# A change to a kernel

A Trainium2 kernel in raw Bass. Each change is traced through the code before it is run; then its result is given, and at the end why.

## The inputs

From the reference program:

~~~python
kernel_name = 'mk_xattn_ffn_d1_seqx_r4_61f9c6'
~~~

The reference program's inputs, by name, type and shape:

~~~text
x: float32 [4, 1024, 256]
ctx_1024: float32 [4, 77, 256]
L0_xattn_Wq: float32 [256, 256]
L0_xattn_bq: float32 [256]
L0_xattn_Wk: float32 [256, 256]
L0_xattn_bk: float32 [256]
L0_xattn_Wv: float32 [256, 256]
L0_xattn_bv: float32 [256]
L0_xattn_Wo: float32 [256, 256]
L0_xattn_bo: float32 [256]
L0_ffn_w_fc: float32 [1024, 256]
L0_ffn_b_fc: float32 [1024]
L0_ffn_w_proj: float32 [256, 1024]
L0_ffn_b_proj: float32 [256]
~~~

## The kernel

This version passes the check below. Parts that the changes do not touch are left out, as marked.

~~~python
from contextlib import ExitStack
import concourse.bass as bass
from concourse import mybir
ALU = mybir.AluOpType
ACT = mybir.ActivationFunctionType
AX = mybir.AxisListType
F32 = mybir.dt.float32
BF16 = mybir.dt.bfloat16
I32 = mybir.dt.int32
P = 128
T = 512
S = T // P
# ... lines 13 to 19 left out
        self.i, self.off = i, off
# ... lines 21 to 29 left out
    def at(self, d):
        return Tile(self.i, self.off + d)
# ... lines 32 to 34 left out
        self.b2, self.b1, self.a1, self.a2 = n >= 2, n >= 1, n < last, n < last - 1
tile = Tile
def wait(eng, sem, value):
    if isinstance(value, int) and value <= 0:
        return
    eng.wait_ge(sem, value)
def wait_apart(eng, sem, value, passed):
    wait(eng, sem, value)
    if not isinstance(value, int):
        eng.sem_inc(passed, 1)
# ... lines 45 to 47 left out
def add_magic(v, mag):
    vb, mb = by_block(v, mag)
    return vb, vb, mb, ALU.add
def sub_magic(v, mag, dst):
    vb, mb = by_block(v, mag)
    return dst.rearrange("p (b k) -> p b k", k=32), vb, mb, ALU.subtract
def xattn_ffn(nc, x, ctx_in, Wq, bq, Wk, bk, Wv, bv, Wo, bo, w_fc, b_fc, w_proj, b_proj, out):
    B, SEQ, D = x.shape
    KEYS = ctx_in.shape[1]
    H, DH = 16, 16
    HID = w_fc.shape[0]
    KC = D // P
    G = 2
    PAIRS = H // 2
    MAIN = 64
    SLOT = 16
    KP = MAIN + SLOT
    REST = KEYS - MAIN
    MC = HID // P
    NT = B * SEQ // T
    NB = D // 32
    assert (D, H * DH, T * 2, KC, MC) == (256, D, SEQ, 2, 8) and 0 < REST <= SLOT
    x_t = x.rearrange("b s d -> (b s) d").rearrange("(t p s) d -> t p s d", p=P, s=S)
    out_t = out.rearrange("b s d -> (b s) d").rearrange("(t p s) d -> t p s d", p=P, s=S)
    ctx_rows = ctx_in.rearrange("b k d -> (b k) d")
    CR = B * KEYS
    CONSTS = 11
    es = ExitStack()
    with es:
        def sb(name, shape, dt=F32):
            return es.enter_context(nc.sbuf_tensor(name, shape, dt))
        def sem(name):
            return es.enter_context(nc.semaphore(name))
        ident = sb("ident", [P, P])
# ... lines 82 to 85 left out
        b_qk = sb("b_qk", [P, 2, G])
# ... lines 87 to 89 left out
        head_mask = sb("head_mask", [P, 8], BF16)
        kblk = sb("kblk", [P, B, G, 4, 2 * KEYS], BF16)
        k_all = sb("k_all", [98, B, PAIRS, 2 * KP], BF16)
        k_rest = sb("k_rest", [98, PAIRS, 2 * SLOT], BF16)
        move = sb("move", [P, 4, 5 * 32], BF16)
        v_main = sb("v_main", [P, B, D])
        v_rest = sb("v_rest", [P, B, D])
        v_st = sb("v_st", [P, G, 2 * P])
        pair_head = sb("pair_head", [P, 2])
        parity = sb("parity", [P, 2])
        one_main = sb("one_main", [P, 2 * DH])
        one_rest = sb("one_rest", [P, P])
        one_row = sb("one_row", [1, P])
        bv_row = sb("bv_row", [1, D])
        stage_b = sb("stage_b", [P, MC * D + 2 * HID])
        wf_nat, wp_nat = stage_b[:, 0:MC * D], stage_b[:, MC * D:]
        hq = stage_b[:, :].bitcast(BF16).rearrange("p (u m n) -> p u m n", u=2, n=T)
        stage_c = sb("stage_c", [P, 4 * 2 * D])
        w_nat = stage_c[:, :].rearrange("p (w o d) -> p w o d", w=4, o=2)
        wf_q = stage_c[:, :].bitcast(BF16)[:, 0:MC * D]
        wp_q = stage_c[:, :].bitcast(BF16)[:, MC * D:]
        wf_mag = sb("wf_mag", [P, MC * D // 32])
        wfT = sb("wfT", [P, KC, MC, P], BF16)
        wpT = sb("wpT", [P, MC, D], BF16)
        neg_wsum = sb("neg_wsum", [P, D], BF16)
        x_in = sb("x_in", [P, 2, S, D])
        x_bo = sb("x_bo", [P, 2, S, D])
        stats1 = sb("stats1", [P, S, 6])
        mv1 = sb("mv1", [P, S, 2])
        rstd1 = sb("rstd1", [P, S])
        bias1 = sb("bias1", [P, S])
        stage_a = sb("stage_a", [P, 2 * MC * T])
        stack = stage_a[:, 0:PAIRS * T].bitcast(BF16).rearrange("p (u j n) -> p u j n", u=2, n=T)
# ... lines 123 to 137 stand in the diff
        q_lo = sb("q_lo", [P, G, T], BF16)
        neg_max = sb("neg_max", [P, S, H], BF16)
        maxT = sb("maxT", [H, T], BF16)
# ... lines 141 to 146 stand in the diff
        bias2 = sb("bias2", [P, S])
        xn2 = sb("xn2", [P, S * D])
        mag2 = sb("mag2", [P, S * NB])
        xq = sb("xq", [P, S * D], BF16)
        xqT = sb("xqT", [P, KC, NT * T], BF16)
# ... lines 152 to 156 left out
        ps = es.enter_context(nc.psum_tensor("ps", [P, 8, 512], F32))
        ps_bf = ps[:, :, :].rearrange("p b n -> p (b n)").bitcast(BF16).rearrange("p (b n) -> p b n", b=8)
        s_w = [sem(f"{n}_loaded") for n in ("wk", "wv", "wq", "wo")]
        s_ctx, s_bqk, s_bv, s_bias, s_wf, s_wp = (sem(f"{n}_loaded") for n in ("ctx", "bias_qk", "bias_v", "bias", "wf", "wp"))
        s_x = [sem(f"x_loaded{u}") for u in range(2)]
        s_qst = [sem(f"q_stacked{u}") for u in range(2)]
        s_mst = [sem(f"max_stacked{u}") for u in range(2)]
        s_vst = [sem(f"v_placed{g}") for g in range(G)]
        s_out = [sem(f"out_stored{u}") for u in range(2)]
        s_past_act = sem("waits_past_act")
        s_past_dve, s_past_sp = sem("waits_past_dve"), sem("waits_past_sp")
        s_eye = sem("eye_made")
        s_const = sem("constants_made")
        s_one = sem("ones_made")
        s_tw = sem("w_transposed")
        s_tc = sem("ctx_transposed")
        s_cw = sem("wT_copied")
        s_cc = sem("ctxT_copied")
        s_sel = sem("max_rows_made")
        s_mv = sem("move_made")
        s_cv = sem("ctx_for_v_ready")
# ... lines 178 to 180 left out
        s_k = sem("k_done")
        s_v = sem("v_done")
        s_khi = sem("k_hi_ready")
        s_klo = sem("k_lo_ready")
        s_kblk = sem("kblk_ready")
        s_vn = sem("v_nat_ready")
        s_wq = sem("weights_quantised")
        s_wqs = sem("weight_quant_step")
# ... lines 189 to 199 left out
        s_qlo = sem("q_lo_ready")
# ... lines 201 to 226 left out
        s_mb = sem("mag_hid_ready")
        s_addp = sem("hq_by_pool_ready")
        s_addd = sem("hq_by_dve_ready")
        s_f2 = sem("ffn2_done")
# ... lines 231 to 236 stand in the diff
        def load_x(act, t):
            wait_apart(act, s_xn1, t.n - 1, s_past_act)
            wait_apart(act, s_xb, t.n - 1, s_past_act)
            act.dma_start(x_in[:, t.u, :, :], x_t[t.n, :, :, :]).then_inc(s_x[t.u], 16)
        def load_v(sp, b, g):
            for n, v in enumerate((v_main, v_rest)):
                sp.dma_start(v_st[:, g, n * P:(n + 1) * P], v[:, b, g * P:(g + 1) * P]).then_inc(s_vst[g], 16)
        def stack_q(sp, t):
            wait_apart(sp, s_sa, 10 * (t.n - 1), s_past_sp)
            for r, (q, ready) in enumerate(((q_hi, s_qhi), (q_lo, s_qlo), (q_hi, s_qhi))):
                if r < 2:
                    wait_apart(sp, ready, 2 * t.n + 2, s_past_sp)
                for jj in range(4):
                    sp.dma_start(stack[32 * r:32 * r + 32, t.u, jj:PAIRS:4, :],
                                 q[32 * jj:32 * jj + 32, :, :]).then_inc(s_qst[t.u], 16)
        def stack_max(sp, t):
            wait_apart(sp, s_mTc, t.n + 1, s_past_sp)
            sp.dma_start(stack[96:98, t.u, :, :], maxT[:, :]).then_inc(s_mst[t.u], 16)
        QDMA, MDMA = 12 * 16, 16
        def sp_step(sp, t):
            near = Near(t, NT - 1)
            if near.a1:
                stack_q(sp, t.at(1))
            if near.a1 and t.u == 1:
                wait_apart(sp, s_pv, 10 * t.n + 5, s_past_sp)
                load_v(sp, t.pair + 1, 0)
            if near.a1:
                stack_max(sp, t.at(1))
            if near.a1 and t.u == 1:
                wait_apart(sp, s_pv, 10 * t.n + 10, s_past_sp)
# ... lines 267 to 288 left out
        def pe_ffn2(pe, t, s):
# ... lines 290 to 295 left out
            dst = ps[:, 6 + s // 2, (s % 2) * D:(s % 2) * D + D]
# ... lines 297 to 301 left out
        def pe_step2(pe, t):
# ... lines 303 to 313 left out
            if not near.b1:
                wait(pe, s_xqTc, NT)
            if near.a1:
                pe_magic(pe, t.at(1))
        def phase2_tensor(pe):
            t, last = Tile(0, 0), Tile(0, NT - 1)
            pe.wait_ge(s_exp, 10 * NT)
            pe.wait_ge(s_wc, 2)
            pe_ffn1(pe, t, 0, 2)
            pe.wait_ge(s_att, 2 * NT)
            pe_ffn1(pe, t, 2, 4)
            pe.wait_ge(s_x1, NT - 1)
# ... lines 326 to 333 left out
            pe.wait_ge(s_xqTc, NT - 1)
            pe_magic(pe, t)
            pe.wait_ge(s_x1, NT)
# ... lines 337 to 340 left out
        def act_gelu(act, t, lo, hi):
            for m in range(lo, hi):
# ... lines 343 to 347 left out
                nc.scalar.activation(hid[:, t.u, m, :], ps[:, m % 4, :], ACT.Gelu, bias=b_hid[:, m:m + 1]).then_inc(s_gelu, 1)
        def act_pow(act, t):
            wait(act, s_pt, 3 * t.n + 3)
            wait(act, s_mr, t.n)
            nc.scalar.activation(pow_all[:, :, :].rearrange("p s (b q) -> p s b q", q=4),
                                 pow_tok[:, :].rearrange("p (s b) -> p s b", s=S).unsqueeze(3).to_broadcast([P, S, 32, 4]), ACT.Copy).then_inc(s_pa, 1)
        def act_mag(act, t):
            wait(act, s_mr, t.n + 1)
            wait(act, s_f2, t.n - 1)
            nc.scalar.activation(mag_hid[:, t.u, :], ps[:, 5, :], ACT.Copy).then_inc(s_mb, 1)
# ... lines 358 to 369 left out
        def phase2_scalar(act):
# ... lines 371 to 373 left out
            act.wait_ge(s_pv, 10 * NT)
# ... lines 375 to 398 left out
        def quantise_hid(eng, engine, t, lo, hi, done):
            wait(eng, s_mb, t.n + 1)
            wait(eng, s_f2, t.n - 1)
            engine.tensor_tensor(hq[:, t.u, lo:hi, :], hid[:, t.u, lo:hi, :],
                                 mag_hid[:, t.u, :].unsqueeze(1).to_broadcast([P, hi - lo, T]), ALU.add).then_inc(done, 1)
        def dve_y(dve, t):
# ... lines 405 to 407 left out
            nc.vector.tensor_tensor(y[:, t.u, :, :].rearrange("p s d -> p (s d)"),
                                    ps[:, 6:8, :].rearrange("p b n -> p (b n)"),
                                    x1[:, bass.ds(t.n * (S * D), S * D)], ALU.add).then_inc(s_y, 1)
# ... lines 411 to 435 left out
        def pool_x1b(pool, t):
            nc.gpsimd.tensor_tensor(x1[:, bass.ds(t.n * (S * D), S * D)].rearrange("p (s d) -> p s d", d=D),
                                    x1[:, bass.ds(t.n * (S * D), S * D)].rearrange("p (s d) -> p s d", d=D),
                                    bp_all[:, :].unsqueeze(1).to_broadcast([P, S, D]), ALU.add).then_inc(s_x1b, 1)
        def pool_step2(pool, t):
            for lo, hi in BY_POOL if Near(t, NT - 1).a1 else LAST_BY_POOL:
                quantise_hid(pool, nc.gpsimd, t, lo, hi, s_addp)
            if not Near(t, NT - 1).b2:
                pool_x1b(pool, Tile(0, NT - 2 + t.off))
        def phase2_sync(sp):
            with sp.Fori(0, NT // 2) as i:
                for off in range(2):
                    t = tile(i, off)
                    wait_apart(sp, s_y, t.n + 1, s_past_sp)
                    sp.dma_start(out_t[t.n, :, :, :], y[:, t.u, :, :]).then_inc(s_out[t.u], 16)
            for u in range(2):
                sp.wait_ge(s_out[u], 16 * (NT // 2 + 1))
        def steps(eng, step):
            step(eng, Tile(0, 0))
            step(eng, Tile(0, 1))
            with eng.Fori(0, NT // 2 - 2) as i:
                step(eng, Tile(i, 2))
                step(eng, Tile(i, 3))
            step(eng, Tile(0, NT - 2))
            step(eng, Tile(0, NT - 1))
# ... lines 461 to 472 stand in the diff
                    sp.dma_start(b_qk[:, n, g:g + 1], b[g * P:(g + 1) * P].rearrange("(p o) -> p o", o=1)).then_inc(s_bqk, 16)
            load_w(1, Wv)
            sp.dma_start(bv_row[:, :], bv.rearrange("(o d) -> o d", o=1)).then_inc(s_bv, 16)
            sp.dma_start(x_in[:, 1, :, :], x_t[1, :, :, :]).then_inc(s_x[1], 16)
            load_w(3, Wo)
            sp.dma_start(bo_all[:, :], bo.partition_broadcast(P)).then_inc(s_bias, 16)
            sp.dma_start(wf_nat[:, :], w_fc.rearrange("(p m) d -> p (m d)", m=MC)).then_inc(s_wf, 16)
            sp.dma_start(wp_nat[:, :].rearrange("p (o n) -> p o n", o=2),
                         w_proj.rearrange("(o p) n -> p o n", p=P)).then_inc(s_wp, 16)
            sp.dma_start(bp_all[:, :], b_proj.partition_broadcast(P)).then_inc(s_bias, 16)
            sp.dma_start(b_hid[:, :], b_fc.rearrange("(p m) -> p m", m=MC)).then_inc(s_bias, 16)
            for u in range(2):
# ... lines 485 to 491 stand in the diff
            wait(pool, step, 3 * t.n + 3)
            wait(pool, s_xn1 if mv is mv1 else s_xn2, t.n)
            nc.gpsimd.tensor_tensor(dst[:, :], mv[:, :, 1], neg_half[:, :], ALU.pow).then_inc(done, 1)
            wait(pool, done, 2 * t.n + 1)
            nc.gpsimd.tensor_tensor(bias[:, :], mv[:, :, 0], dst[:, :], ALU.mult).then_inc(done, 1)
        def add_bo(pool, t):
            wait(pool, s_x[t.u], 16 * (t.pair + 1))
            wait(pool, s_x1, t.n - 1)
            nc.gpsimd.tensor_tensor(x_bo[:, t.u, :, :], x_in[:, t.u, :, :],
                                    bo_all[:, :].unsqueeze(1).to_broadcast([P, S, D]), ALU.add).then_inc(s_xb, 1)
        def pool_xq(pool, t):
            wait(pool, s_qt2, 5 * t.n + 4)
# ... lines 504 to 509 stand in the diff
                rstd(pool, t.at(2), mv1, rstd1, bias1, s_ln1, s_rs1)
            if near.b2:
                pool_xq(pool, t.at(-2))
# ... lines 513 to 518 stand in the diff
        def _(pool):
            g = nc.gpsimd
            g.memset(ident[:, :], 0.0).then_inc(s_eye, 1)
            g.memset(ident_bf[:, :], 0.0).then_inc(s_eye, 1)
            g.memset(magic_eye[:, :], 0.0).then_inc(s_eye, 1)
            g.memset(neg_half[:, :], -0.5).then_inc(s_const, 1)
            for n, (m, v) in enumerate(((ident, 1.0), (ident_bf, 1.0), (magic_eye, MAGIC_BF))):
# ... lines 526 to 528 left out
            g.memset(head_mask[:, :], 1.0).then_inc(s_const, 1)
            g.memset(one_rest[:, :], 1.0).then_inc(s_const, 1)
            pool.wait_ge(s_const, 3)
            g.affine_select(out=head_mask[:, :], in_=head_mask[:, :], compare_op=ALU.is_ge, fill=0.0, base=0,
                            pattern=[[-DH, 8]], channel_multiplier=1).then_inc(s_const, 1)
            rest = one_rest[:, :].rearrange("p (j c) -> p j c", c=2 * DH)
# ... lines 535 to 537 left out
            g.affine_select(out=head_mask[:, :], in_=head_mask[:, :], compare_op=ALU.is_ge, fill=0.0, base=DH - 1,
                            pattern=[[DH, 8]], channel_multiplier=-1).then_inc(s_const, 1)
            g.affine_select(out=rest, in_=rest, compare_op=ALU.is_ge, fill=0.0, base=2 * REST - 1,
                            pattern=[[2 * SLOT, 4], [0, 2 * DH]], channel_multiplier=-1).then_inc(s_const, 1)
            g.memset(move[:, :, :], 0.0).then_inc(s_const, 1)
            g.memset(ctx_rest[:, :, :, :], 0.0).then_inc(s_const, 1)
# ... lines 544 to 546 left out
            g.memset(k_all[:, :, :, 2 * KEYS:].rearrange("p b j k -> p (b j) k"), 0.0).then_inc(s_const, 1)
            pool.wait_ge(s_const, CONSTS)
            rstd(pool, first, mv1, rstd1, bias1, s_ln1, s_rs1)
            rstd(pool, first.next, mv1, rstd1, bias1, s_ln1, s_rs1)
            pool.wait_ge(s_bias, 16 * 3)
            add_bo(pool, first)
            steps(pool, pool_step)
            last = Tile(0, NT - 1)
# ... lines 555 to 558 left out
        def pe_xT(pe, t):
            wait(pe, s_xn1, t.n + 1)
            wait(pe, s_qlo, 2 * t.n)
            wait(pe, s_x1, t.n - 2)
            for k in range(KC):
                for s in range(S):
                    i = nc.tensor.transpose(ps[:, MI + k, s * P:(s + 1) * P], xn1[:, s, k * P:(k + 1) * P], ident[:, :])
                i.then_inc(s_xT, 1)
        def pe_q(pe, t, g, k):
            wait(pe, s_xTc, 2 * t.n + 2)
            i = nc.tensor.matmul(ps[:, MI + g, :], wT[:, 2, k, g * P:(g + 1) * P], xnT[:, k, :],
                                 start=(k == 0), stop=(k == KC - 1))
            if k == KC - 1:
                i.then_inc(s_q, 1)
        def pe_q_but_last(pe, t):
            for g, k in ((0, 0), (0, 1), (1, 0)):
                pe_q(pe, t, g, k)
        def pe_max_scores(pe, t, n):
# ... lines 577 to 583 stand in the diff
                wait(pe, s_xqTc, t.n - 3)
            nc.tensor.matmul(ps[:, SB0 + f, 0:4 * KEYS], q_hi[:, g, s * P:(s + 1) * P],
                             kblk[:, t.pair, g, 2 * f:2 * f + 2, 0:2 * KEYS], start=True, stop=True).then_inc(s_sb, 1)
        def pe_maxT(pe, t):
# ... lines 588 to 591 left out
        def pe_scores(pe, t, n):
# ... lines 593 to 598 left out
            if j == 0:
                for jj in range(4):
                    i = nc.tensor.matmul(ps[32 * jj:32 * jj + 32, SA0 + n % 2, :], k_rest[:, 4 * g + jj, :],
                                         stack[0:98, t.u, 4 * g + jj, :], start=True, stop=True)
            else:
                i = nc.tensor.matmul(ps[:, SA0 + n % 2, :], k_all[0:98, t.pair, 4 * g + j - 1, 0:2 * MAIN],
                                     stack[0:98, t.u, 4 * g + j - 1, :], start=True, stop=True)
            i.then_inc(s_sa, 1)
        def pe_pv(pe, t, n, ones):
            g, j = n // 5, n % 5
            if j == 0:
                if not ones:
# ... lines 611 to 623 left out
        def pe_wo(pe, t, s, q_read=0):
            if s == 0:
                wait(pe, s_att, 2 * t.n + 2)
                wait(pe, s_qlo, q_read)
# ... lines 628 to 633 left out
        def pe_xqT(pe, t, mx_read):
            wait(pe, s_xq, t.n + 1)
            wait(pe, s_mx, mx_read)
            for k in range(KC):
                for s in range(S):
                    i = nc.tensor.transpose(ps_bf[:, SB0 + 1, k * T + s * P:k * T + (s + 1) * P],
                                            xq[:, s * D + k * P:s * D + (k + 1) * P], ident_bf[:, :])
            i.then_inc(s_xqT, 1)
        def pe_ffn_weights(pe, n):
            pe.wait_ge(s_wq, n + 1)
            pe.wait_ge(s_mTc, NT)
            pe.wait_ge(s_xqTc, NT - 3 + n)
            for f in range(2):
                if n:
                    pe.wait_ge(s_wc, 2)
                for m in range(8):
                    if n == 0:
                        src = wf_q.rearrange("p (m d) -> p m d", m=MC)[:, m, f * P:(f + 1) * P]
                    else:
                        src = wp_q.rearrange("p (o r m) -> p o m r", o=2, m=MC)[:, m % 2, 4 * f + m // 2, :]
                    i = nc.tensor.transpose(ps_bf[:, SB0 + f, m * P:(m + 1) * P], src, ident_bf[:, :])
                i.then_inc(s_wt, 1)
        def pe_step(pe, t):
            near = Near(t, NT - 1)
# ... lines 658 to 660 left out
            def max_units(*units):
                if near.a1:
                    for unit in units:
                        pe_max_scores(pe, t.at(1), unit)
            def products(n, between=()):
                pe_pv(pe, t, n, 0)
# ... lines 667 to 672 stand in the diff
            if not near.a1:
                pe_ffn_weights(pe, 0)
            products(0)
# ... lines 676 to 684 left out
            products(4)
            scores(6)
            max_units(4, 5)
# ... lines 688 to 694 stand in the diff
            scores(7)
            products(5)
            max_units(8, 9)
# ... lines 698 to 703 stand in the diff
            scores(9)
            products(7)
            products(8)
            if near.a1:
                pe_maxT(pe, t.at(1))
            products(9)
            if near.b2:
                pe_xqT(pe, t.at(-2), 16 * (t.n + 2) if near.a1 else 16 * NT)
            if not near.a1:
                pe_ffn_weights(pe, 1)
            if near.a2:
                pe_q_but_last(pe, t.at(2))
        def pe_wT(pe, n, bank, read):
            pe.wait_ge(s_w[n], 16)
            wait(pe, s_cw, read)
            for k in range(KC):
                for o in range(2):
                    i = nc.tensor.transpose(ps[:, bank, (2 * k + o) * P:(2 * k + o + 1) * P],
                                            w_nat[:, n, o, k * P:(k + 1) * P], ident[:, :])
            i.then_inc(s_tw, 1)
        def pe_move_k(pe, j):
            g, jj = j // 4, j % 4
            wait(pe, s_kall, 2 * (j - 1))
# ... lines 727 to 735 stand in the diff
            i.then_inc(s_v, 1)
        @block.tensor
        def _(pe):
            pe.wait_ge(s_eye, 6)
            pe.wait_ge(s_ctx, 32)
            for k in range(KC):
                for c in range(3):
                    r = min(P, CR - c * P)
# ... lines 744 to 749 stand in the diff
                for k in range(KC):
# ... lines 751 to 786 stand in the diff
            wait(act, s_q, 2 * t.n)
            wait(act, s_xT, 2 * t.n + k + 1)
            nc.scalar.activation(xnT[:, k, :], ps[:, MI + k, :], ACT.Copy).then_inc(s_xTc, 1)
        def act_qhi(act, t, g):
            wait(act, s_q, 2 * t.n + g + 1)
            if g == 0:
                wait(act, s_sb, 16 * t.n)
                prev_stacked(act, t)
            nc.scalar.activation(q_hi[:, g, :], ps[:, MI + g, :], ACT.Identity,
                                 bias=b_qk[:, 0, g:g + 1]).then_inc(s_qhi, 1)
        def prev_stacked(eng, t):
            if isinstance(t.n, int) and t.n == 0:
# ... lines 799 to 801 left out
        def act_maxT(act, t):
            wait(act, s_mT, t.n + 1)
            if not (isinstance(t.n, int) and t.n == 0):
                wait(act, s_mst[1 - t.u], MDMA * (t.pair + t.u))
            nc.scalar.activation(maxT[:, :], ps_bf[0:H, SB0, 0:T], ACT.Copy).then_inc(s_mTc, 1)
        def act_exp(act, t, n):
            wait(act, s_sa, 10 * t.n + n + 1)
            wait(act, s_pv, 10 * t.n + n - 4)
            nc.scalar.activation(prob[:, n % 5, :], ps[:, SA0 + n % 2, :], ACT.Exp, scale=DH ** -0.5).then_inc(s_exp, 1)
        def act_rsum(act, t, g):
            wait(act, s_pv, 10 * t.n + 5 * (g + 1))
            wait(act, s_rsum, 2 * t.n + g)
            nc.scalar.activation(ln_sum[:, :], ps[:, PVV + 1, :], ACT.Ln).then_inc(s_ln, 1)
# ... lines 815 to 817 left out
        def act_xqT(act, t):
            wait(act, s_xqT, t.n + 1)
            nc.scalar.activation(xqT[:, :, bass.ds(t.n * T, T)], ps_bf[:, SB0 + 1, :].rearrange("p (k n) -> p k n", k=KC),
                                 ACT.Copy).then_inc(s_xqTc, 1)
        def act_xn1(act, t, s):
            if s == 0:
                wait(act, s_rs1, 2 * t.n + 2)
                wait(act, s_xT, 2 * t.n)
            i = nc.scalar.activation(xn1[:, s, :], x_in[:, t.u, s, :], ACT.Identity, bias=bias1[:, s:s + 1],
                                     scale=rstd1[:, s:s + 1])
            if s == S - 1:
                i.then_inc(s_xn1, 1)
        def act_xn2(act, t, s):
# ... lines 831 to 833 left out
            i = nc.scalar.activation(xn2[:, s * D:(s + 1) * D], x1[:, bass.ds(t.n * (S * D) + s * D, D)], ACT.Identity,
                                     bias=bias2[:, s:s + 1], scale=rstd2[:, s:s + 1])
            if s == S - 1:
# ... lines 837 to 842 stand in the diff
                dst = wpT[:, 4 * f:4 * (f + 1), :] if n else wfT[:, f, :, :]
                nc.scalar.activation(dst.rearrange("p a b -> p (a b)"), ps_bf[:, SB0 + f, :], ACT.Copy).then_inc(s_wc, 1)
        def act_step(act, t):
            near = Near(t, NT - 1)
# ... lines 847 to 850 left out
            if near.a1:
                act_qhi(act, t.at(1), 0)
                act_qhi(act, t.at(1), 1)
            if near.b2:
                act_xn2(act, t.at(-2), 0)
            if not near.a1:
# ... lines 857 to 862 stand in the diff
                    act_rsum(act, t, 0)
                    if near.a1 and t.u == 1:
                        act_k_rest(act, t.pair + 1)
                    if near.a2:
                        for s in range(S):
                            act_xn1(act, t.at(2), s)
                if near.a2 and n == 8:
                    for k in range(KC):
                        act_xT(act, t.at(2), k)
            if near.a1:
                act_maxT(act, t.at(1))
            act_rsum(act, t, 1)
            if near.b2:
                act_xqT(act, t.at(-2))
            if not near.a1:
                act_ffn_weights(act, 1)
# ... lines 879 to 888 stand in the diff
                act.wait_ge(s_tc, k + 1)
                nc.scalar.activation(ctxT[:, k, :], ps[:, 4 + k, 0:CR], ACT.Copy).then_inc(s_cc, 1)
            def act_wT(n, made):
                act.wait_ge(s_tw, made)
# ... lines 893 to 927 stand in the diff
                for i in range(2):
                    nc.scalar.activation(k_all[0:96, :, j, i:2 * KEYS:2],
# ... lines 930 to 938 stand in the diff
        def dve_stats(dve, t, src, st, mv, step):
            wait_apart(dve, s_rs1 if mv is mv1 else s_rs2, 2 * t.n, s_past_dve)
            for s in range(S):
                i = nc.vector.bn_stats(st[:, s, :], src(s))
# ... lines 943 to 948 left out
            nc.vector.tensor_scalar(mv[:, :, 0], mv[:, :, 0], -1.0, None, ALU.mult)
            nc.vector.tensor_scalar(mv[:, :, 1], mv[:, :, 1], EPS, None, ALU.add).then_inc(step, 1)
        def dve_ln1_stats(dve, t):
            wait(dve, s_x[t.u], 16 * (t.pair + 1))
            dve_stats(dve, t, lambda s: x_in[:, t.u, s, :], stats1, mv1, s_ln1)
        def dve_x1(dve, t):
            wait(dve, s_wo, t.n + 1)
            wait(dve, s_xb, t.n + 1)
            nc.vector.tensor_tensor(x1[:, bass.ds(t.n * (S * D), S * D)],
                                    ps[:, MI:MI + 2, :].rearrange("p b n -> p (b n)"),
                                    x_bo[:, t.u, :, :].rearrange("p s d -> p (s d)"), ALU.add).then_inc(s_x1, 1)
        def dve_ln2_stats(dve, t):
            wait_apart(dve, s_x1, t.n + 1, s_past_dve)
            dve_stats(dve, t, lambda s: x1[:, bass.ds(t.n * (S * D) + s * D, D)], stats2, mv2, s_ln2)
# ... lines 963 to 966 left out
        def magic(dve, v, mag, step, base):
            nc.vector.tensor_reduce(mag, v.rearrange("p (b k) -> p b k", k=32), AX.X, ALU.max,
                                    apply_absolute_value=True).then_inc(step, 1)
            wait(dve, step, base + 1)
            nc.vector.tensor_scalar(mag, mag, TINY, None, ALU.max).then_inc(step, 1)
            wait(dve, step, base + 2)
            nc.vector.tensor_scalar(mag.bitcast(I32), mag.bitcast(I32), EXP_MASK, None, ALU.bitwise_and).then_inc(step, 1)
            wait(dve, step, base + 3)
            nc.vector.tensor_scalar(mag, mag, MAGIC, None, ALU.mult).then_inc(step, 1)
        def dve_qlo(dve, t):
            for g in range(G):
# ... lines 978 to 980 left out
                nc.vector.scalar_tensor_tensor(q_lo[:, g, :], ps[:, MI + g, :], b_qk[:, 0, g:g + 1], q_hi[:, g, :],
                                               ALU.add, ALU.subtract).then_inc(s_qlo, 1)
        def dve_max(dve, t, n):
            s, g, f = n // 4, n // 2 % 2, n % 2
            wait(dve, s_sb, 16 * t.n + n + 1)
            if n == 0:
                wait(dve, s_mT, t.n)
            h = 8 * g + 4 * f
            nc.vector.tensor_reduce(neg_max[:, s, :].rearrange("p (i j) -> p j i", i=2)[:, h // 2:h // 2 + 2, :],
                                    ps[:, SB0 + f, 0:4 * KEYS].rearrange("p (j k i) -> p j i k", j=2, i=2),
                                    AX.X, ALU.max, negate=True).then_inc(s_mx, 1)
        def dve_attn(dve, t, g):
# ... lines 993 to 998 stand in the diff
                dve_qlo(dve, t.at(1))
                for m in range(4):
# ... lines 1001 to 1021 stand in the diff
                for m in range(8, 16):
                    dve_max(dve, t.at(1), m)
            if near.b1:
# ... lines 1025 to 1047 stand in the diff
            dve.wait_ge(s_one, 2)
            nc.vector.tensor_copy(one_main[:, :].rearrange("p (i d) -> p i d", i=2),
                                  parity[:, :].unsqueeze(2).to_broadcast([P, 2, DH])).then_inc(s_one, 1)
            rest = one_rest[:, :].rearrange("p (j i d) -> p j i d", i=2, d=DH)
            nc.vector.tensor_tensor(rest, rest, parity[:, :].unsqueeze(1).unsqueeze(3).to_broadcast([P, 4, 2, DH]),
                                    ALU.mult).then_inc(s_one, 1)
            eyes = ident_bf[:, :].rearrange("p (j c) -> p j c", j=4)
# ... lines 1055 to 1094 stand in the diff
        "L0_xattn_Wo", "L0_xattn_bo", "L0_ffn_w_fc", "L0_ffn_b_fc", "L0_ffn_w_proj", "L0_ffn_b_proj"]
def kernel(**inputs):
    import numpy as _np
    import concourse.bacc as _bacc
# ... lines 1099 to 1102 left out
    for name in _INS:
        a = _np.ascontiguousarray(inputs[name])
        arrays[f"in_{name}_dram"] = a
        args.append(nc.dram_tensor(f"in_{name}_dram", a.shape, _mybir.dt.from_np(a.dtype), kind="ExternalInput").ap())
# ... lines 1107 to 1110 left out
~~~

## The check

Each version is built for the chip and then run in the instruction-level simulator with its race detector on. The run must end, and the outputs must be finite and agree with the reference within bounds. A version can fail by a data race, a semaphore race, a deadlock, NaN or inf, wrong values, a read of memory that it has not written, or a refusal by the build. The simulator fills memory that was never written with NaN and refuses most reads of bytes that still belong to an earlier tile. The race detector takes semaphore waits and drains, with what follows from them, as order. Queue order serves between TensorE's matmuls and transposes, except in the row-tile case below; on another engine it does not order a compute instruction's write after an earlier compute instruction's read, whatever the distance. It also counts as data races, when nothing orders them, two engines on one PSUM bank and 32-partition quadrant, reads included; two matmuls from different row tiles of one tiling mode into one bank and quadrant; and two Pool instructions in which different Q7 cores both read or both write the same 16 partitions, the cores being counted from each operand's start partition. A wait on an engine's compute instruction covers its earlier compute instructions. Most reads of SBUF or PSUM bytes last written under another tensor's name are refused, padding included.

## Change 1, to the kernel above

~~~diff
--- before.py
+++ after.py
@@ -123,15 +123,6 @@
         prob = stage_a[:, 8 * T:13 * T].rearrange("p (k n) -> p k n", n=T)
         xn1 = stage_a[:, 13 * T:15 * T].rearrange("p (s d) -> p s d", d=D)
         ln_sum = stage_a[:, 15 * T:16 * T]
-        ctx_nat = stage_a[:, 8 * D:11 * D].rearrange("p (c d) -> p c d", d=D)
-        ctxT = stage_a[:, 11 * D:11 * D + KC * CR].rearrange("p (k n) -> p k n", k=KC)
-        o_kT = 11 * D + KC * CR
-        kT = stage_a[:, o_kT:o_kT + G * CR].bitcast(BF16).rearrange("p (a g n) -> p a g n", a=2, g=G)
-        kT_hi, kT_lo = kT[:, 0, :, :], kT[:, 1, :, :]
-        o_cv = o_kT + G * CR
-        ctx_main = stage_a[:, o_cv:o_cv + KC * B * P].rearrange("p (k b n) -> p k b n", k=KC, b=B)
-        ctx_rest = stage_a[:, o_cv + KC * B * P:o_cv + 2 * KC * B * P].rearrange("p (k b n) -> p k b n", k=KC, b=B)
-        assert o_cv + 2 * KC * B * P <= 13 * T
         hid = stage_a[:, :].rearrange("p (u m n) -> p u m n", u=2, n=T)
         xnT = sb("xnT", [P, KC, T])
         q_hi = sb("q_hi", [P, G, T], BF16)
@@ -141,6 +132,17 @@
         rsum = sb("rsum", [P, G, T])
         attnT = [sb("attnT", [P, G, T])[:, :, :], wT[:, 0:2, :, :].rearrange("p w k d -> p w (k d)")]
         x1 = sb("x1", [P, NT * S * D])
+        at = [NT // 2 * S * D]
+        def early(cols):
+            at[0] += cols
+            return x1[:, at[0] - cols:at[0]]
+        ctx_nat = early(3 * D).rearrange("p (c d) -> p c d", d=D)
+        ctxT = early(KC * CR).rearrange("p (k n) -> p k n", k=KC)
+        kT = early(G * CR).bitcast(BF16).rearrange("p (a g n) -> p a g n", a=2, g=G)
+        kT_hi, kT_lo = kT[:, 0, :, :], kT[:, 1, :, :]
+        ctx_main = early(KC * B * P).rearrange("p (k b n) -> p k b n", k=KC, b=B)
+        ctx_rest = early(KC * B * P).rearrange("p (k b n) -> p k b n", k=KC, b=B)
+        assert at[0] <= NT * S * D
         stats2 = sb("stats2", [P, S, 6])
         mv2 = sb("mv2", [P, S, 2])
         rstd2 = sb("rstd2", [P, S])
@@ -231,6 +233,7 @@
         s_x1b = sem("x1_bp_ready")
         s_y = sem("y_ready")
         SA0, PVV, SB0, MI = 0, 2, 4, 6
+        V_BANK = (PVV, MI, MI + 1, MI)
         BY_POOL, BY_DVE = ((0, 1), (1, 2), (2, 3), (3, 4), (6, 7), (7, 8)), ((4, 5), (5, 6))
         LAST_BY_POOL, LAST_BY_DVE = ((0, 2), (6, 7)), ((2, 4), (4, 6), (7, 8))
         first = Tile(0, 0)
@@ -461,12 +464,12 @@
         block = es.enter_context(nc.Block())
         @block.sync
         def _(sp):
+            def load_w(n, w):
+                sp.dma_start(w_nat[:, n, :, :], w.rearrange("(o p) d -> p o d", p=P)).then_inc(s_w[n], 16)
             sp.dma_start(ctx_nat[:, 0:2, :], ctx_rows[0:2 * P, :].rearrange("(c p) d -> p c d", p=P)).then_inc(s_ctx, 16)
             sp.dma_start(ctx_nat[0:CR - 2 * P, 2, :], ctx_rows[2 * P:CR, :]).then_inc(s_ctx, 16)
-            def load_w(n, w):
-                sp.dma_start(w_nat[:, n, :, :], w.rearrange("(o p) d -> p o d", p=P)).then_inc(s_w[n], 16)
+            sp.dma_start(x_in[:, 0, :, :], x_t[0, :, :, :]).then_inc(s_x[0], 16)
             load_w(0, Wk)
-            sp.dma_start(x_in[:, 0, :, :], x_t[0, :, :, :]).then_inc(s_x[0], 16)
             load_w(2, Wq)
             for n, b in enumerate((bq, bk)):
                 for g in range(G):
@@ -485,7 +488,6 @@
                 sp.sem_inc(s_out[u], 16)
             stack_q(sp, first)
             stack_max(sp, first)
-            wait_apart(sp, s_kblk, G * B, s_past_sp)
             steps(sp, sp_step)
             phase2_sync(sp)
         def rstd(pool, t, mv, dst, bias, step, done):
@@ -504,6 +506,13 @@
             nc.gpsimd.tensor_tensor(*add_magic(xn2[:, :], mag2[:, :])).then_inc(s_qt2, 1)
             wait(pool, s_qt2, 5 * t.n + 5)
             nc.gpsimd.tensor_tensor(*sub_magic(xn2[:, :], mag2[:, :], xq[:, :])).then_inc(s_xq, 1)
+        def quantise_weights(pool, n):
+            w, dst = ((wf_nat, wf_q), (wp_nat, wp_q))[n]
+            pool.wait_ge(s_tw, 4)
+            pool.wait_ge(s_wqs, 5 * n + 4)
+            nc.gpsimd.tensor_tensor(*add_magic(w, wf_mag[:, :])).then_inc(s_wqs, 1)
+            pool.wait_ge(s_wqs, 5 * n + 5)
+            nc.gpsimd.tensor_tensor(*sub_magic(w, wf_mag[:, :], dst)).then_inc(s_wq, 1)
         def pool_step(pool, t):
             near = Near(t, NT - 1)
             if near.a2:
@@ -513,6 +522,8 @@
                 pool_x1b(pool, t.at(-2))
             if near.a1:
                 add_bo(pool, t.at(1))
+            if not near.b2:
+                quantise_weights(pool, t.off)
             if near.b1:
                 rstd(pool, t.at(-1), mv2, rstd2, bias2, s_ln2, s_rs2)
         @block.gpsimd
@@ -577,7 +588,7 @@
             s, g, f = n // 4, n // 2 % 2, n % 2
             if n == 0:
                 wait(pe, s_qhi, 2 * t.n + 2)
-                wait(pe, s_kblk, G if isinstance(t.n, int) and t.n == 0 else G * B)
+                wait(pe, s_kblk, G * (t.n // 2 + 1) if isinstance(t.n, int) and t.n < 3 else G * B)
                 wait(pe, s_mTc, t.n)
             wait(pe, s_mx, 16 * t.n + n - 1)
             if n == 1:
@@ -667,6 +678,8 @@
                 max_units(*between)
                 pe_pv(pe, t, n, 1)
             scores(0, 1)
+            if not near.b2:
+                pe.wait_ge(s_sel, 1 + t.off)
             if near.a1:
                 pe_q(pe, t.at(1), 1, 1)
             scores(2)
@@ -688,7 +701,13 @@
             if near.b1:
                 for s in range(3):
                     pe_wo(pe, t.at(-1), s, 2 * t.n + (4 if near.a1 else 2))
+            if not near.b1:
+                wait(pe, s_qlo, 2 * t.n + 4)
+                pe_v(pe, 1)
+                pe_v(pe, 2)
             max_units(6)
+            if not near.b1:
+                pe_v(pe, 3)
             if near.b1:
                 pe_wo(pe, t.at(-1), 3)
             max_units(7)
@@ -698,6 +717,8 @@
             scores(8)
             products(6, (10, 11))
             max_units(12, 13)
+            if not near.b1:
+                pe.wait_ge(s_vn, 2 * B)
             if near.a2:
                 pe_xT(pe, t.at(2))
             max_units(14, 15)
@@ -727,9 +748,10 @@
             nc.tensor.matmul(ps[0:96, j % 2, 0:CR], move[:, jj, 0:96], kT_hi[:, g, :], start=True, stop=False)
             nc.tensor.matmul(ps[0:96, j % 2, 0:CR], move[:, jj, 64:160], kT_lo[:, g, :], start=False, stop=True).then_inc(s_k3, 1)
         def pe_v(pe, b):
+            wait(pe, s_cv, 4 * (b + 1))
             wait(pe, s_vn, 2 * (b - 1))
             for n, c in enumerate((ctx_main, ctx_rest)):
-                dst = ps[:, 2 + b % 2, n * D:(n + 1) * D]
+                dst = ps[:, V_BANK[b], n * D:(n + 1) * D]
                 for k in range(KC):
                     nc.tensor.matmul(dst, c[:, k, b, :], wT[:, 1, k, :], start=(k == 0), stop=False)
                 i = nc.tensor.matmul(dst, one_row[:, :], bv_row[:, :], start=False, stop=True)
@@ -744,6 +766,7 @@
                     i = nc.tensor.transpose(ps[:, 4 + k, c * P:c * P + r], ctx_nat[0:r, c, k * P:(k + 1) * P], ident[0:r, 0:r])
                 i.then_inc(s_tc, 1)
             pe_wT(pe, 0, 0, 0)
+            pe_wT(pe, 2, 1, 0)
             pe.wait_ge(s_cc, 2)
             pe.wait_ge(s_cw, 1)
             for g in range(G):
@@ -751,36 +774,30 @@
                     i = nc.tensor.matmul(ps[:, 2 + g, 0:CR], wT[:, 0, k, g * P:(g + 1) * P], ctxT[:, k, :],
                                          start=(k == 0), stop=(k == KC - 1))
                 i.then_inc(s_k, 1)
-            pe_wT(pe, 2, 1, 0)
+                if g == 0:
+                    pe_xT(pe, first)
+            pe.wait_ge(s_cw, 2)
             pe_wT(pe, 1, 0, 1)
+            pe_q_but_last(pe, first)
+            pe_q(pe, first, 1, 1)
+            pe_wT(pe, 3, 1, 2)
+            pe.wait_ge(s_mv, 2)
+            pe.wait_ge(s_cw, 4)
             pe.wait_ge(s_klo, G)
             pe.wait_ge(s_bv, 16)
-            pe.wait_ge(s_cv, 2 * B)
             pe.wait_ge(s_const, CONSTS)
-            pe.wait_ge(s_cw, 3)
-            pe_v(pe, 0)
-            pe_xT(pe, first)
-            pe_v(pe, 1)
-            pe_wT(pe, 3, 1, 2)
-            pe_q_but_last(pe, first)
-            pe_q(pe, first, 1, 1)
-            pe_v(pe, 2)
-            pe.wait_ge(s_kblk, G)
-            pe.wait_ge(s_mv, 2)
-            pe.wait_ge(s_cw, 4)
             for n in range(16):
                 pe_max_scores(pe, first, n)
                 if n % 2 == 1:
                     pe_move_k(pe, n // 2)
-                if n == 3:
-                    pe_v(pe, 3)
-                if n == 8:
+                if n == 9:
                     pe_xT(pe, first.next)
             pe_maxT(pe, first)
             pe_q_but_last(pe, first.next)
-            pe.wait_ge(s_vn, 2 * B)
+            pe_v(pe, 0)
+            pe.wait_ge(s_vn, 2)
             pe.wait_ge(s_kall, 2 * PAIRS)
-            pe.wait_ge(s_sel, 2)
+            pe.wait_ge(s_sel, 1)
             steps(pe, pe_step)
             phase2_tensor(pe)
         def act_xT(act, t, k):
@@ -837,6 +854,19 @@
                 i.then_inc(s_xn2, 1)
         def act_k_rest(act, b):
             nc.scalar.activation(k_rest[:, :, :], k_all[:, b, :, 2 * MAIN:], ACT.Copy).then_inc(s_kr, 1)
+        def act_max_rows(b):
+            nc.scalar.activation(k_all[96:98, b:b + 2, :, 0:2 * KEYS].rearrange("p b j (k i) -> p (b j) k i", i=2),
+                                 ident[96:98, 96:98].unsqueeze(1).unsqueeze(1).to_broadcast([2, 2 * PAIRS, KEYS, 2]),
+                                 ACT.Copy).then_inc(s_sel, 1)
+        def act_ctx(b):
+            for k in range(KC):
+                rows = ctxT[:, k, b * KEYS:(b + 1) * KEYS]
+                nc.scalar.activation(ctx_main[:, k, b, :].rearrange("p (n i) -> p n i", i=2),
+                                     rows[:, 0:MAIN].unsqueeze(2).to_broadcast([P, MAIN, 2]), ACT.Copy).then_inc(s_cv, 1)
+                dst = ctx_rest[:, k, b, :].rearrange("p (j n i) -> p j n i", j=4, i=2)
+                nc.scalar.activation(dst[:, :, 0:REST, :],
+                                     rows[:, MAIN:].unsqueeze(1).unsqueeze(3).to_broadcast([P, 4, REST, 2]),
+                                     ACT.Copy).then_inc(s_cv, 1)
         def act_ffn_weights(act, n):
             for f in range(2):
                 act.wait_ge(s_wt, 2 * n + f + 1)
@@ -857,6 +887,10 @@
                 act_ffn_weights(act, 0)
             for n in range(2, 10):
                 act_exp(act, t, n)
+                if not near.b1 and 2 <= n < 5:
+                    act_ctx(n - 1)
+                if not near.b1 and n == 7:
+                    act_max_rows(2)
                 if near.b2 and 2 <= n < 5:
                     act_xn2(act, t.at(-2), n - 1)
                 if n == 5:
@@ -879,10 +913,6 @@
         @block.scalar
         def _(act):
             act.preload_act_table_set("natural_log_exp_and_others")
-            def act_max_rows(b):
-                nc.scalar.activation(k_all[96:98, b:b + 2, :, 0:2 * KEYS].rearrange("p b j (k i) -> p (b j) k i", i=2),
-                                     ident[96:98, 96:98].unsqueeze(1).unsqueeze(1).to_broadcast([2, 2 * PAIRS, KEYS, 2]),
-                                     ACT.Copy).then_inc(s_sel, 1)
             act.wait_ge(s_eye, 4)
             act_max_rows(0)
             for k in range(KC):
@@ -893,35 +923,29 @@
                 nc.scalar.activation(wT[:, n, :, :].rearrange("p k d -> p (k d)"), ps[:, (made - 1) % 2, :],
                                      ACT.Copy).then_inc(s_cw, 1)
             act_wT(0, 1)
+            act_wT(2, 2)
+            for s in range(S):
+                act_xn1(act, first, s)
+            act.wait_ge(s_bqk, 16 * 2 * G)
+            def act_khi(g):
+                act.wait_ge(s_k, g + 1)
+                nc.scalar.activation(kT_hi[:, g, :], ps[:, 2 + g, 0:CR], ACT.Identity, bias=b_qk[:, 1, g:g + 1]).then_inc(s_khi, 1)
+            act_khi(0)
+            for k in range(KC):
+                act_xT(act, first, k)
+            act_khi(1)
+            act_wT(1, 3)
+            for g in range(G):
+                act_qhi(act, first, g)
+            act_wT(3, 4)
             act.wait_ge(s_const, CONSTS)
             act.wait_ge(s_cc, 2)
-            for k in range(KC):
-                rows = ctxT[:, k, :].rearrange("p (b n) -> p b n", b=B)
-                nc.scalar.activation(ctx_main[:, k, :, :].rearrange("p b (n i) -> p b n i", i=2),
-                                     rows[:, :, 0:MAIN].unsqueeze(3).to_broadcast([P, B, MAIN, 2]), ACT.Copy)
-                for b in range(B):
-                    dst = ctx_rest[:, k, b, :].rearrange("p (j n i) -> p j n i", j=4, i=2)
-                    nc.scalar.activation(dst[:, :, 0:REST, :],
-                                         rows[:, b, MAIN:].unsqueeze(1).unsqueeze(3).to_broadcast([P, 4, REST, 2]),
-                                         ACT.Copy).then_inc(s_cv, 1)
-            act.wait_ge(s_bqk, 16 * 2 * G)
-            for g in range(G):
-                act.wait_ge(s_k, g + 1)
-                nc.scalar.activation(kT_hi[:, g, :], ps[:, 2 + g, 0:CR], ACT.Identity, bias=b_qk[:, 1, g:g + 1]).then_inc(s_khi, 1)
-            act_wT(2, 2)
-            act_wT(1, 3)
-            for s in range(S):
-                act_xn1(act, first, s)
-            for k in range(KC):
-                act_xT(act, first, k)
-            act_wT(3, 4)
-            for g in range(G):
-                act_qhi(act, first, g)
+            act_ctx(0)
             for s in range(S):
                 act_xn1(act, first.next, s)
             act.wait_ge(s_one, 2)
             for j in range(PAIRS):
-                if j == 4:
+                if j == 5:
                     for k in range(KC):
                         act_xT(act, first.next, k)
                 act.wait_ge(s_k3, j + 1)
@@ -930,9 +954,8 @@
                                          ps[0:96, j % 2, 0:CR].rearrange("p (b k) -> p b k", b=B),
                                          ACT.Copy, scale=pair_head[0:96, i:i + 1]).then_inc(s_kall, 1)
             act_maxT(act, first)
-            act_max_rows(2)
             wait(act, s_kall, 2 * PAIRS)
-            wait(act, s_sel, 2)
+            wait(act, s_sel, 1)
             act_k_rest(act, 0)
             steps(act, act_step)
             phase2_scalar(act)
@@ -993,6 +1016,21 @@
             wait(dve, s_rsum, 2 * t.n + g + 1)
             wait(dve, s_wo, t.n - 1)
             nc.vector.tensor_tensor(attnT[t.u][:, g, :], ps[:, PVV, :], rsum[:, g, :], ALU.mult).then_inc(s_att, 1)
+        def block_k(b):
+            for g in range(G):
+                mask = head_mask[:, :].rearrange("p (j i) -> p j i", i=2).unsqueeze(3).to_broadcast([P, 4, 2, KEYS])
+                src = kT_hi[:, g, b * KEYS:(b + 1) * KEYS].unsqueeze(1).unsqueeze(1).to_broadcast([P, 4, 2, KEYS])
+                dst = kblk[:, b, g, :, :].rearrange("p j (k i) -> p j i k", i=2)
+                nc.vector.tensor_tensor(dst, src, mask, ALU.mult).then_inc(s_kblk, 1)
+        def diagonal_v(dve, b):
+            dve.wait_ge(s_v, b + 1)
+            for n, ones in enumerate((one_main, one_rest)):
+                w = ones.shape[1]
+                dst = v_st[:, :, n * P:(n + 1) * P] if b == 0 else (v_main, v_rest)[n][:, b, :].rearrange("p (g c) -> p g c", g=G)
+                nc.vector.tensor_tensor(dst.rearrange("p g (r c) -> p g r c", c=w),
+                                        ps[:, V_BANK[b], n * D:(n + 1) * D].rearrange("p (g r c) -> p g r c", g=G, c=w),
+                                        ones[:, :].unsqueeze(1).unsqueeze(1).to_broadcast([P, G, P // w, w]),
+                                        ALU.mult).then_inc(s_vn, 1)
         def dve_step(dve, t):
             near = Near(t, NT - 1)
             if near.a1:
@@ -1001,21 +1039,23 @@
                     dve_max(dve, t.at(1), m)
             if near.a2:
                 dve_ln1_stats(dve, t.at(2))
-            if not near.a1:
-                for part in range(3):
-                    quantise_weights(dve, 1, part)
             dve_attn(dve, t, 0)
             if near.a1:
                 for m in range(4, 6):
                     dve_max(dve, t.at(1), m)
             if near.b2:
                 dve_amax2(dve, t.at(-2))
-            if near.a1:
-                for m in range(6, 8):
-                    dve_max(dve, t.at(1), m)
             if not near.b1:
-                quantise_weights(dve, 0, 0)
-                quantise_weights(dve, 0, 1)
+                diagonal_v(dve, 1)
+                diagonal_v(dve, 2)
+            if near.a1:
+                dve_max(dve, t.at(1), 6)
+            if not near.b1:
+                diagonal_v(dve, 3)
+            if near.a1:
+                dve_max(dve, t.at(1), 7)
+            if not near.b2:
+                block_k(t.off + 1)
             if near.b1:
                 dve_x1(dve, t.at(-1))
             if near.a1:
@@ -1025,23 +1065,16 @@
                 dve_ln2_stats(dve, t.at(-1))
             dve_attn(dve, t, 1)
             if not near.b1:
-                quantise_weights(dve, 0, 2)
-        def quantise_weights(dve, n, part):
-            w, dst, loaded = ((wf_nat, wf_q, s_wf), (wp_nat, wp_q, s_wp))[n]
-            if part == 0:
-                dve.wait_ge(loaded, 16)
-                dve.wait_ge(s_tw, 4)
-                if n:
-                    dve.wait_ge(s_wq, n)
-                magic(dve, w[:, :], wf_mag[:, :], s_wqs, 5 * n)
-            if part == 1:
-                wait(dve, s_wqs, 5 * n + 4)
-                nc.vector.tensor_tensor(*add_magic(w[:, :], wf_mag[:, :])).then_inc(s_wqs, 1)
-            if part == 2:
-                wait(dve, s_wqs, 5 * n + 5)
-                nc.vector.tensor_tensor(*sub_magic(w[:, :], wf_mag[:, :], dst[:, :])).then_inc(s_wq, 1)
+                weights_magic(dve, 1)
+            elif not near.b2:
+                block_k(3)
+        def weights_magic(dve, n):
+            dve.wait_ge((s_wf, s_wp)[n], 16)
+            wait(dve, s_wq, n)
+            magic(dve, (wf_nat, wp_nat)[n], wf_mag[:, :], s_wqs, 5 * n)
         @block.vector
         def _(dve):
+            dve_ln1_stats(dve, first)
             dve.wait_ge(s_const, CONSTS)
             nc.vector.tensor_reduce(parity[:, :], ident[:, :].rearrange("p (c i) -> p i c", i=2), AX.X, ALU.max).then_inc(s_one, 1)
             nc.vector.tensor_reduce(pair_head[:, :], head_mask[:, :].rearrange("p (j i) -> p i j", i=2), AX.X, ALU.max).then_inc(s_one, 1)
@@ -1055,40 +1088,19 @@
             nc.vector.tensor_copy(move[:, :, 0:64].rearrange("p j (r c) -> p j r c", r=2),
                                   eyes.unsqueeze(2).to_broadcast([P, 4, 2, 32])).then_inc(s_mv, 1)
             nc.vector.tensor_copy(move[:, :, 128:160], eyes).then_inc(s_mv, 1)
-            dve_ln1_stats(dve, first)
             dve.wait_ge(s_bqk, 16 * 2 * G)
             for g in range(G):
                 dve.wait_ge(s_khi, g + 1)
                 nc.vector.scalar_tensor_tensor(kT_lo[:, g, :], ps[:, 2 + g, 0:CR], b_qk[:, 1, g:g + 1], kT_hi[:, g, :],
                                                ALU.add, ALU.subtract).then_inc(s_klo, 1)
-            def block_k(b):
-                for g in range(G):
-                    mask = head_mask[:, :].rearrange("p (j i) -> p j i", i=2).unsqueeze(3).to_broadcast([P, 4, 2, KEYS])
-                    src = kT_hi[:, g, b * KEYS:(b + 1) * KEYS].unsqueeze(1).unsqueeze(1).to_broadcast([P, 4, 2, KEYS])
-                    dst = kblk[:, b, g, :, :].rearrange("p j (k i) -> p j i k", i=2)
-                    nc.vector.tensor_tensor(dst, src, mask, ALU.mult).then_inc(s_kblk, 1)
-            def diagonal_v(b):
-                dve.wait_ge(s_v, b + 1)
-                for n, ones in enumerate((one_main, one_rest)):
-                    w = ones.shape[1]
-                    shape = [P, G, P // w, w]
-                    dst = v_st[:, :, n * P:(n + 1) * P] if b == 0 else (v_main, v_rest)[n][:, b, :].rearrange("p (g c) -> p g c", g=G)
-                    nc.vector.tensor_tensor(dst.rearrange("p g (r c) -> p g r c", c=w),
-                                            ps[:, 2 + b % 2, n * D:(n + 1) * D].rearrange("p (g r c) -> p g r c", g=G, c=w),
-                                            ones[:, :].unsqueeze(1).unsqueeze(1).to_broadcast(shape), ALU.mult).then_inc(s_vn, 1)
             block_k(0)
             dve_ln1_stats(dve, first.next)
-            dve.wait_ge(s_one, 4)
-            diagonal_v(0)
-            diagonal_v(1)
             dve_qlo(dve, first)
-            diagonal_v(2)
             for n in range(16):
                 dve_max(dve, first, n)
-                if n == 5:
-                    diagonal_v(3)
-            for b in range(1, B):
-                block_k(b)
+            dve.wait_ge(s_one, 4)
+            diagonal_v(dve, 0)
+            weights_magic(dve, 0)
             steps(dve, dve_step)
             phase2_vector(dve)
 _INS = ["x", "ctx_1024", "L0_xattn_Wq", "L0_xattn_bq", "L0_xattn_Wk", "L0_xattn_bk", "L0_xattn_Wv", "L0_xattn_bv",
~~~

### Trace

1. Hunks in order.
 - ctx_nat, ctxT, kT, ctx_main, ctx_rest leave stage_a for x1, from column 4096 on.
 - V_BANK = banks 2, 6, 7, 6.
 - SP: x tile 0 loads before Wk; the s_kblk wait before `steps` goes.
 - Weight quantising is split: DVE keeps the magnitudes, Pool adds and subtracts (s_wqs, s_wq).
 - PE: s_kblk threshold by tile, s_sel waits, pe_v(1..3) in step 0, an s_vn wait, preamble reordered.
 - ACT: act_ctx(b) per batch (s_cv), act_max_rows(2) in step 0, preamble reordered.
 - DVE: diagonal_v(1..3) and block_k(1..3) move into steps 0 and 1; ln1 stats of tile 0 come first.

2. Sizes. `act_max_rows(2)` over b:b+2 gives B=4, hence NT=8; x1 has 8192 columns. KEYS is at most 80, so CR is at most 320. From 4096: ctx_nat to 4864, ctxT to 5504, kT to 6144, ctx_main to 7168, ctx_rest to 8192. Even the extreme meets `assert at[0] <= NT * S * D`. The bytes are written under x1's name and read under it. ctx_main is filled whole (64·2=128 per batch); ctx_rest has the Pool memset, ordered before ACT by `act.wait_ge(s_const, CONSTS)`.

3. Does dve_x1 overwrite the scratch too soon? Tiles 0 to 3 use columns below 4096. dve_x1(4) runs in step 5. It waits `s_wo, t.n + 1` from PE, and PE has by then passed s_cv ≥ 16 in pe_v(3), so the ACT reads of ctxT are ordered, as are PE's own reads. kT_hi is the delicate one: DVE reads it in block_k(3), and DVE itself writes over it in dve_x1(5), where queue order does not count for a write after a read. The chain is block_k(3) → s_kblk=8 → PE's wait for G*B in step 2 → s_wo → DVE. That orders it.

4. What did the removed SP wait on s_kblk protect? stack covers stage_a columns 0:4096, and kT used to lie there. With kT in x1, stack_q has nothing left there to spoil; prob (4096:6656) likewise no longer meets ctx_main.

5. The s_kblk thresholds. Tiles 0 and 1 use pair 0 and wait 2; tile 2 uses pair 1 and waits 4; later tiles wait 8. DVE gives 2 in the preamble, 4 in step 0, 6 in the middle of step 1 and 8 at its end. PE needs 4 in step 1 and 8 in step 2, and DVE's step 1 needs nothing from PE's step 2 in the printed lines. No cycle.

6. PE and ACT preamble. PE transposes Wk into bank 0, Wq into 1, Wv into 0 after s_cw ≥ 1, Wo into 1 after s_cw ≥ 2; act_wT reads `(made - 1) % 2` = 0, 1, 0, 1 in the order 0, 2, 1, 3. These match. PE does K g=0, then pe_xT(first), needing s_xn1=1. ACT reaches xn1 after two wT copies and s_rs1 ≥ 2, which needs DVE's stats, now first on DVE and waiting only for x, and Pool's rstd. ACT then waits s_k ≥ 1 (already issued), s_xT, s_k ≥ 2. Each is earlier on PE than anything PE awaits from ACT beyond it. Wq is read after `pe.wait_ge(s_cw, 2)`.

7. Later preamble. pe_xT(first.next) is at n=9, after move 4. ACT takes its copies at j=5, after kall=10. move 5 needs kall 8, move 6 needs 10, move 7 needs 12; the last comes after act_xT, whose s_xT is already issued. No hang. act_xn1(first.next) waits s_xT ≥ 2 and so does not overwrite xn1 early. Banks 0 and 1 are free for moves through s_cw ≥ 4, banks 4 and 5 through s_cc ≥ 2, which PE has passed.

8. pe_v(0) in bank 2: the K readers are ACT khi and DVE klo, and klo follows khi by s_khi; PE waited `s_klo, G`. s_cv ≥ 4 matches four increments per act_ctx. diagonal_v(0) gives s_vn=2, which PE awaits before the PV products use bank 2.

9. pe_v(1..3) in step 0, banks 6, 7, 6. Does q of tile 1 still sit there? PE waits s_qlo ≥ 4, both groups of tile 1 read by DVE; ACT's q_hi reads are covered by PE's own s_qhi ≥ 4 at unit 0. pe_v(2) waits s_vn ≥ 2. pe_v(3) reuses bank 6 after s_vn ≥ 4, that is diagonal_v(1). pe_xT(2) rewrites 6 and 7 only after `s_vn, 2 * B` = 8. pe_wo is absent in step 0. So no two engines meet on these banks.

10. Could that exchange hang? DVE: attn(0,0), max 4, 5, diag 1, diag 2, max 6, diag 3, max 7, block_k(1), max 8 to 15. PE: products(4), units 4, 5, v1, v2, unit 6 (s_mx ≥ 21, given by max 4), v3 (s_vn ≥ 4), unit 7 (s_mx ≥ 22, max 5), then units 8, 9, which need max 6 and 7. Every DVE wait has its PE instruction earlier. s_cv: act_ctx(1), (2), (3) follow exp 2, 3, 4 and hold no wait of their own, so 8, 12 and 16 arrive.

11. attnT[1] lies over wT[:, 0:2], and pe_v still reads wT[:, 1] in step 0. The first write there is dve_attn of tile 1, awaiting s_rsum, which ACT gives after s_pv of step 1, later on PE than pe_v(3). Ordered.

12. load_v(1) reads v_main[:, 1], with no s_vn wait on SP. SP waits s_pv ≥ 15 in step 1, and PE passed s_vn ≥ 8 in step 0. Transitively closed.

13. Quantising. DVE takes s_wqs to 4; Pool adds (5), waits 5, subtracts (s_wq=1). DVE's second magic waits s_wq ≥ 1 before rewriting wf_mag, then waits 6, 7, 8 and ends at 9; Pool waits 9, then 10. Increments of the two engines never overlap. stage_c is free by `s_tw, 4`. Pool step 0 needs ln1 stats of tile 2, earlier on DVE than weights_magic(1), so no cycle. Operands are SBUF only, and the Trainium skill bars Pool from PSUM.

14. act_max_rows(2) writes batches 2 and 3 while PE reads pair 0. PE waits s_sel ≥ 2 in step 1. ACT's own later read in act_k_rest(2), step 3, follows through s_sa from PE.

15. Weighing: no place led to a fault. The riskiest access is dve_x1(5) over kT_hi, closed by the s_kblk wait of 8 on PE and `wait(dve, s_wo, t.n + 1)`. Several helper lines are left out, which leaves some doubt. The forecast is a pass.

Verdict before the run: it passes the check (chance of passing: 83 in 100).

### Result

The version passed the check.

## Why change 1 passed

A near version failed with a data race:

~~~text
PsumBankConflict: PSUM bank conflict (core 0): DVE READ(ps) and the earlier PE WRITE(ps) both use PSUM bank 6, partitions 0-31, and nothing orders them: the earlier instruction is PE instruction #136 and engine DVE is only synchronized with PE instructions through #127.
Prior Instruction I-826 :  PE Matmult out=[dt.float32@ps_set+3072:[[4096, 128], [1, 256]]] in=[dt.float32@wT_set+768:[[2048, 128], [1, 256]], dt.float32@x1_set+6992:[[8192, 128], [1, 128]]] start_tensor_calc=False stop_tensor_calc=False tile_size=(128, 128) tile_position=(0, 0) 
[cut]
~~~

From that version to this one:

~~~diff
--- before.py
+++ after.py
@@ -750,5 +750,5 @@
         def pe_v(pe, b):
             wait(pe, s_cv, 4 * (b + 1))
-            wait(pe, s_vn, 2 * (b - 2))
+            wait(pe, s_vn, 2 * (b - 1))
             for n, c in enumerate((ctx_main, ctx_rest)):
                 dst = ps[:, V_BANK[b], n * D:(n + 1) * D]
~~~

The place that the near version breaks is PSUM bank 6. `V_BANK = (PVV, MI, MI + 1, MI)` gives both batch 1 and batch 3 bank 6, so `pe_v(3)` overwrites what `diagonal_v(1)` reads on DVE. `wait(pe, s_vn, 2 * (b - 1))` keeps them apart: for b=3 it waits for 4, two increments from `diagonal_v(0)` and two from `diagonal_v(1)`.

The near version's `2 * (b - 2)` waits for only 2, which `diagonal_v(0)` alone meets. Its message fits. Output offset 3072 is 6·512, bank 6. `wT_set+768` is weight 1, k=1. `x1_set+6992` is `ctx_main` at k=1, b=3, if CR is 308, which the assert on KEYS allows. So the PE write is `pe_v(3)`. The DVE read is likely `diagonal_v(1)`: if #127 ends `pe_v(1)`, six matmuls of `pe_v(2)`, unit 6 and the k=0 matmul put k=1 at #136.

The rule is the checker's: two engines on one PSUM bank and quadrant need an order. The Trainium skill's PSUM page agrees and says the hardware does not arbitrate.

The trace in hindsight. The forecast was right. Step 9 decided it: "pe_v(3) reuses bank 6 after s_vn ≥ 4, that is diagonal_v(1)". The near run confirms that this wait is needed. Step 15 ranked `dve_x1(5)` over `kT_hi` as riskiest; that is also ordered, through `s_kblk` and `s_wo`, but no run shown isolates it.

Recounted: s_cv 4 per `act_ctx`; s_mx 21 and 22 for units 6 and 7; s_kblk 2, 4, 8; s_wqs 4, 5, 9, 10. The message confirms 8192 columns of x1.

Steps 8, 9, 11, 12 and 14 lean partly on left-out bodies, such as `pe_pv`, the waits of `dve_qlo` and the end of `act_rsum`. The pass settles these doubts for the checker only.

To carry over. When a change remaps PSUM banks or moves the matmuls that fill them, list which earlier result shares each bank and check that the writer's wait counts the reader of that very result, not merely one before it.
